# A change to a kernel

A Trainium2 kernel in Tile for eight cores. Each change is traced through the code before it is run; then its result is given, and at the end why.

## The inputs

From the reference program:

~~~python
kernel_name = 'mk_decoder_preln_d1_seqx_r8_5b6403'
~~~

The reference program's inputs, by name, type and shape, before any split over the cores:

~~~text
x: bfloat16 [32, 128, 128]
ctx_1024: bfloat16 [32, 77, 128]
L0_attn_Wq: bfloat16 [128, 128]
L0_attn_bq: bfloat16 [128]
L0_attn_Wk: bfloat16 [128, 128]
L0_attn_bk: bfloat16 [128]
L0_attn_Wv: bfloat16 [128, 128]
L0_attn_bv: bfloat16 [128]
L0_attn_Wp: bfloat16 [128, 128]
L0_attn_bp: bfloat16 [128]
L0_xattn_Wq: bfloat16 [128, 128]
L0_xattn_bq: bfloat16 [128]
L0_xattn_Wk: bfloat16 [128, 128]
L0_xattn_bk: bfloat16 [128]
L0_xattn_Wv: bfloat16 [128, 128]
L0_xattn_bv: bfloat16 [128]
L0_xattn_Wo: bfloat16 [128, 128]
L0_xattn_bo: bfloat16 [128]
L0_ffn_Wg: bfloat16 [128, 8]
L0_ffn_bg: bfloat16 [8]
L0_ffn_W1: bfloat16 [8, 128, 512]
L0_ffn_b1: bfloat16 [8, 512]
L0_ffn_W2: bfloat16 [8, 512, 128]
L0_ffn_b2: bfloat16 [8, 128]
L0_ffn_gamma: bfloat16 [128]
L0_ffn_beta: bfloat16 [128]
~~~

## The kernel

This version passes the check below.

~~~python
import numpy as np
import ml_dtypes
from contextlib import ExitStack
from concourse import bass, mybir
from concourse.libnrt import (
    PhysicalAddress,
    get_dma_mask_from_physical,
    logical_to_physical_core_id,
)
BF = mybir.dt.bfloat16
F32 = mybir.dt.float32
ACT = mybir.ActivationFunctionType
OP = mybir.AluOpType
AX = mybir.AxisListType
ET = mybir.EngineType
SHARD = ("core_a", "core_b", "hbm")
PSUM = bass.MemoryType.PSUM
NK = 77
VW = 56
SC = float(1.0 / np.sqrt(8.0))
def input_shard_spec():
    return {"x": (SHARD, None, None), "ctx_1024": (SHARD, None, None)}
def _consts():
    d = np.arange(128)
    inv = 1.0 / 10000.0 ** (np.arange(0, 8, 2, dtype=np.float32) / 8)
    fr = np.arange(128, dtype=np.float32)[None, :] * inv[(d % 8) // 2][:, None]
    cos = np.cos(fr)
    sin = np.sin(fr) * np.where(d % 2 == 0, -1.0, 1.0)[:, None]
    f32 = np.concatenate([cos, sin], axis=1).astype(np.float32)
    mask = np.zeros((128, 4, 128), np.float32)
    for j in range(4):
        mask[(d % 32) // 8 == j, j, :] = 1.0
    bf = np.concatenate([np.eye(128, dtype=np.float32), mask.reshape(128, 512)], axis=1)
    return f32, bf.astype(ml_dtypes.bfloat16)
def kernel(tc, ins, outs):
    nc = tc.nc
    out = outs[0]
    f32c, bfc = _consts()
    d_f32 = nc.inline_tensor(f32c, name="c_f32")
    d_bf = nc.inline_tensor(bfc, name="c_bf")
    P = lambda s: "L0_" + s
    with ExitStack() as ctx:
        cpool = ctx.enter_context(tc.tile_pool(name="const", bufs=1))
        wk = ctx.enter_context(tc.tile_pool(name="work", bufs=2))
        hp = ctx.enter_context(tc.tile_pool(name="hid", bufs=3))
        ps_s = ctx.enter_context(tc.tile_pool(name="ps_s", bufs=2, space=PSUM))
        ps_m = ctx.enter_context(tc.tile_pool(name="ps_m", bufs=3, space=PSUM))
        ps_w = ctx.enter_context(tc.tile_pool(name="ps_w", bufs=1, space=PSUM))
        ctx.enter_context(tc.manual_schedule())
        def ct(name, shape, dt=BF):
            return cpool.tile(shape, dt, name=name)
        def mps(shape, dt=F32):
            return ps_m.tile(shape, dt, name="mp", tag="mp")
        sp = nc.sync
        xb = ct("xb", [128, 4, 128])
        cb = ct("cb", [128, 640])
        cf = ct("cf", [128, 256], F32)
        ident = cb[:, 0:128]
        mask4 = cb[:, 128:640].rearrange("p (j t) -> p j t", j=4)
        cosT, sinT = cf[:, 0:128], cf[:, 128:256]
        ones = ct("ones", [128, 256])
        nc.vector.memset(ones[:], 1.0)
        nhalf = ct("nhalf", [128, 2], F32)
        nc.vector.memset(nhalf[:], -0.5)
        eps = ct("eps", [128, 1], F32)
        nc.vector.memset(eps[:], 1e-5)
        rows = ct("rows", [128, 10, 128])
        BQ, BK, BQS, BKS, BV, BP, CQ, CK, CV, CO = range(10)
        nc.gpsimd.memset(rows[:], 0.0)
        xv = ins["x"][:, :, :].rearrange("b t d -> t b d")
        sp.dma_start(out=xb[:, 0:2, :], in_=xv[:, 0:2, :])
        sp.dma_start(out=xb[:, 2:4, :], in_=xv[:, 2:4, :])
        sp.dma_start(out=cb[:], in_=d_bf[:, :])
        def loadw(name, key, eng=sp):
            t = ct(name, [128, 128])
            eng.dma_start(out=t[:], in_=ins[P(key)][:, :])
            return t
        def loadrow(i, key, eng=sp):
            eng.dma_start(out=rows[0:1, i, :], in_=ins[P(key)][None, :])
        wq = loadw("wq", "attn_Wq")
        wkk = loadw("wk", "attn_Wk")
        loadrow(BQ, "attn_bq")
        loadrow(BK, "attn_bk")
        sp.dma_start(out=cf[:], in_=d_f32[:, :])
        wv = loadw("wv", "attn_Wv")
        loadrow(BV, "attn_bv")
        cx = ct("cx", [NK, 4, 128])
        sp.dma_start(out=cx[:], in_=ins["ctx_1024"][:, :, :].rearrange("b k d -> k b d"))
        w2r = ct("w2r", [128, 4, 128])
        WK2, WV2, WQ2, WO2 = range(4)
        def loadx(i, key):
            sp.dma_start(out=w2r[:, i, :], in_=ins[P("xattn_" + key)][:, :])
        loadx(WK2, "Wk")
        loadx(WV2, "Wv")
        loadx(WQ2, "Wq")
        loadx(WO2, "Wo")
        loadrow(CK, "xattn_bk")
        loadrow(CV, "xattn_bv")
        wp = loadw("wp", "attn_Wp")
        loadrow(BP, "attn_bp")
        loadrow(CQ, "xattn_bq")
        loadrow(CO, "xattn_bo")
        xp = ct("xp", [128, 2, 2, 128])
        for p in range(2):
            sp.dma_start(
                out=xp[:, p],
                in_=ins["x"][2 * p : 2 * p + 2, :, :].flatten().rearrange("(t i d) -> t i d", i=2, d=128),
            )
        w1 = ct("w1", [128, 8, 512])
        wl = ct("wl", [128, 8, 512])
        wg = ct("wg", [128, 8])
        wgl = ct("wgl", [128, 8])
        w2 = ct("w2", [128, 8, 4, 128])
        b2 = ct("b2", [128, 2, 128])
        gam = ct("gam", [128, 128])
        bet = ct("bet", [128, 128])
        nc.gpsimd.memset(b2[:], 0.0)
        W1 = ins[P("ffn_W1")]
        sp.dma_start(out=wg[0:127, :], in_=ins[P("ffn_Wg")][0:127, :])
        sp.dma_start(out=wg[127:128, :], in_=ins[P("ffn_bg")][None, :])
        sp.dma_start(out=wgl[:], in_=ins[P("ffn_Wg")][127:128, :].to_broadcast([128, 8]))
        sp.dma_start(out=w1[0:127, :, :], in_=W1[:, 0:127, :].rearrange("e d h -> d e h"))
        sp.dma_start(out=w1[127:128, :, :], in_=ins[P("ffn_b1")][:, :].unsqueeze(0))
        sp.dma_start(
            out=wl[:], in_=W1[:, 127:128, :].rearrange("e o h -> o e h").to_broadcast([128, 8, 512])
        )
        sp.dma_start(
            out=w2[:], in_=ins[P("ffn_W2")][:, :, :].rearrange("e (c p) d -> p e c d", p=128)
        )
        for b in range(2):
            sp.dma_start(out=b2[8 * b : 8 * b + 8, b, :], in_=ins[P("ffn_b2")][:, :])
        sp.dma_start(out=gam[:], in_=ins[P("ffn_gamma")][None, :].to_broadcast([128, 128]))
        sp.dma_start(out=bet[:], in_=ins[P("ffn_beta")][None, :].to_broadcast([128, 128]))
        onesp = ct("onesp", [128, VW])
        nc.gpsimd.memset(onesp[:], 0.0)
        nc.gpsimd.memset(onesp[:, 24:32], 1.0)
        va = ct("va", [128, 4, 16, VW])
        vx = ct("vx", [NK, 4, 16, VW])
        for p in range(2):
            nc.vector.memset(va[:, 2 * p : 2 * p + 2], 0.0)
        xhb = [ct(f"xhb{p}", [128, 2, 128]) for p in range(2)]
        cbb = [ct(f"cbb{p}", [128, 128]) for p in range(2)]
        every = [ct(f"every{p}", [128, 8, 2, 128]) for p in range(2)]
        wsw = ct("wsw", [128, 2, 128])
        def swap(copy, dst, src):
            o = dst.rearrange("p (c s) -> p c s", s=2)
            v = src.rearrange("p (c s) -> p c s", s=2)
            copy(out=o[:, :, 0], in_=v[:, :, 1])
            copy(out=o[:, :, 1], in_=v[:, :, 0])
        def ln_moments(srcs, mv=None):
            n = len(srcs)
            st = wk.tile([128, n, 6], F32, name="st", tag=f"st{n}")
            if mv is None:
                mv = wk.tile([128, n, 2], F32, name="mv", tag=f"mv{n}", bufs=4)
            for i, src in enumerate(srcs):
                nc.vector.bn_stats(out=st[:, i, :], in_=src)
            for i in range(n):
                nc.vector.bn_aggr(out=mv[:, i, :], in_=st[:, i, :])
            return mv
        def ln_stats(srcs, into=None):
            n = len(srcs)
            mv = ln_moments(srcs, into and into[0])
            ve = wk.tile([128, n], F32, name="ve", tag=f"ve{n}")
            nc.vector.tensor_scalar(
                out=ve[:].unsqueeze(2), in0=mv[:, :, 1:2], scalar1=1e-5, scalar2=None, op0=OP.add
            )
            rs = into[1] if into else wk.tile([128, n], F32, name="rs", tag=f"rs{n}", bufs=4)
            nc.gpsimd.tensor_tensor(out=rs[:], in0=ve[:], in1=nhalf[:, 0:n], op=OP.pow)
            return mv, rs
        def ln_apply(dst, src, mv, rs, i=0):
            nc.vector.tensor_scalar(
                out=dst,
                in0=src,
                scalar1=mv[:, i, 0:1],
                scalar2=rs[:, i : i + 1],
                op0=OP.subtract,
                op1=OP.mult,
            )
        def turn(shape, dt=F32):
            return ps_w.tile(shape, dt, name="wps", tag="wps")
        wps = turn([128, 512])
        def warm(n, rhs=None):
            rhs = cb[:, 0:512] if rhs is None else rhs
            w = rhs.shape[-1]
            for _ in range(n):
                nc.tensor.matmul(wps[:, 512 - w : 512], ones[:, 0:128], rhs, start=True, stop=True)
        flat = lambda t: t.rearrange("p b t -> p (b t)")
        pself = [[ct(f"ps{b}{h}", [128, 8, 128]) for h in range(2)] for b in range(4)]
        pcross = [[ct(f"pc{b}{h}", [NK, 8, 128]) for h in range(2)] for b in range(4)]
        xhT = [ct(f"xhT{p}", [128, 2, 128]) for p in range(2)]
        comb = [ct(f"comb{p}", [128, 2, 8], F32) for p in range(2)]
        acc = [ct(f"acc{p}", [128, 2, 128], F32) for p in range(2)]
        xbt = [ct(f"xbt{p}", [128, 2, 128], F32) for p in range(2)]
        xh = [ct(f"xh{p}", [128, 2, 128], F32) for p in range(2)]
        q2m = [ct(f"q2m{b}", [128, 4, 128]) for b in range(4)]
        xn = [ct(f"xn{p}", [128, 2, 128]) for p in range(2)]
        xt = [ct(f"xt{p}", [128, 2, 128]) for p in range(2)]
        n2 = [ct(f"n2{b}", [128, 128]) for b in range(4)]
        t2 = [ct(f"t2{b}", [128, 128]) for b in range(4)]
        qk = ct("qk", [128, 2, 512])
        qm = ct("qm", [128, 4, 4, 128])
        def ln1(p):
            src = [xb[:, 2 * p + b, :] for b in range(2)]
            mv = ln_moments(src)
            lv = wk.tile([128, 2], F32, name="lv", tag="lv")
            nc.scalar.activation(out=lv[:].unsqueeze(2), in_=mv[:, :, 1:2], func=ACT.Ln, bias=eps[:])
            rs = wk.tile([128, 2], F32, name="rs", tag="rs2", bufs=4)
            nc.scalar.activation(out=rs[:], in_=lv[:], func=ACT.Exp, scale=-0.5)
            sts1[p] = src, mv, rs
        def ln1_apply(p):
            src, mv, rs = sts1[p]
            for b in range(2):
                ln_apply(xn[p][:, b, :], src[b], mv, rs, b)
        def tr1(p):
            pt = mps([128, 2, 128], BF)
            for b in range(2):
                nc.tensor.transpose(pt[:, b, :], xn[p][:, b, :], ident)
            nc.scalar.copy(out=xt[p][:], in_=pt[:])
        def proj(p):
            if p == 0:
                pq = ps_s.tile([128, 4, 256], F32, name="pq", tag="s")
                qs = [pq[:, i, :] for i in range(4)]
                halves = [pq[:, 0:2, :], pq[:, 2:4, :]]
            else:
                halves = [mps([128, 2, 256]) for _ in range(2)]
                qs = [h[:, i, :] for h in halves for i in range(2)]
            for i, (w, r) in enumerate(
                ((wq[:], BQ), (wkk[:], BK), (wsw[:, 0, :], BQS), (wsw[:, 1, :], BKS))
            ):
                nc.tensor.matmul(qs[i], rows[:, r, :], ones[:], start=True, stop=False)
                nc.tensor.matmul(qs[i], w, flat(xt[p][:]), start=False, stop=True)
            return halves
        def rope(p, pq, bs):
            n = len(bs)
            sl = slice(128 * bs[0], 128 * bs[-1] + 128)
            ta = wk.tile([128, 2, n, 128], BF, name="ta", tag=f"ta{n}")
            tb = wk.tile([128, 2, n, 128], BF, name="tb", tag=f"tb{n}")
            for t, i, cs in ((ta, 0, cosT), (tb, 1, sinT)):
                nc.vector.tensor_tensor(
                    out=t[:],
                    in0=pq[i][:, :, sl].rearrange("p i (b t) -> p i b t", b=n),
                    in1=cs.unsqueeze(1).unsqueeze(1).to_broadcast([128, 2, n, 128]),
                    op=OP.mult,
                )
            nc.vector.tensor_tensor(
                out=qk[:, :, 256 * p + sl.start : 256 * p + sl.stop], in0=ta[:].rearrange("p i b t -> p i (b t)"),
                in1=tb[:].rearrange("p i b t -> p i (b t)"), op=OP.add,
            )
            for b in bs:
                nc.vector.tensor_tensor(
                    out=qm[:, 2 * p + b],
                    in0=qk[:, 0:1, 256 * p + 128 * b : 256 * p + 128 * b + 128].to_broadcast([128, 4, 128]),
                    in1=mask4,
                    op=OP.mult,
                )
        def vself(p):
            pv = mps([128, 2, 128])
            for b in range(2):
                nc.tensor.matmul(pv[:, b, :], ones[:, 0:128], rows[:, BV, :], start=True, stop=False)
                nc.tensor.matmul(pv[:, b, :], xt[p][:, b, :], wv[:], start=False, stop=True)
            for b in range(2):
                nc.scalar.copy(out=va[:, 2 * p + b, :, 24:32], in_=pv[:, b, :].rearrange("p (h d) -> p h d", d=8))
        stile = {}
        def smm(i, hf):
            b = i % 4
            if i < 4:
                n, keys, q = 128, qk[:, 1, 128 * b : 128 * b + 128], qm[:, b]
            else:
                n, keys, q = NK, kx[:, b, :], q2m[b][:]
            s = ps_s.tile([128, 2, 512], F32, name="s", tag="s")
            for gg in range(2):
                g = 2 * hf + gg
                nc.tensor.matmul(
                    s[0:n, gg, :],
                    keys[32 * g : 32 * g + 32, :],
                    q[32 * g : 32 * g + 32, :, :].rearrange("p j t -> p (j t)"),
                    start=True,
                    stop=True,
                )
            stile[i, hf] = (s, n)
        def sexp(i, hf):
            s, n = stile.pop((i, hf))
            nc.scalar.activation(
                out=(pself if i < 4 else pcross)[i % 4][hf][:].rearrange("p h t -> p (h t)"),
                in_=s[0:n].rearrange("p a t -> p (a t)"),
                func=ACT.Exp,
                scale=SC,
            )
        def values(po, n, probs, vals):
            for j in range(4):
                for g in range(4):
                    h = 4 * g + j
                    lo = 24 - 8 * j
                    nc.tensor.matmul(
                        po[32 * g : 32 * g + 32, :],
                        onesp[0:n, lo : lo + 32] if vals is None else vals[:, h, lo : lo + 32],
                        probs[h // 8][:, h % 8, :],
                        start=j == 0,
                        stop=j == 3,
                    )
        ots = ct("ots", [128, 4, 128])
        otc = ct("otc", [128, 4, 128])
        sts = [None] * 8
        sts1 = {}
        po = {}
        def fill(ap, n):
            w = ap.shape[-1]
            for _ in range(n):
                nc.tensor.matmul(ap, ones[:, 0:128], cb[:, 0:w], start=True, stop=True)
        def dens(i):
            if i not in po:
                po[i] = mps([128, 2, 128])
            values(po[i][:, 1], 128 if i < 4 else NK, (pself if i < 4 else pcross)[i % 4], None)
        def vals(i):
            b = i % 4
            pv[i] = po[i][:, 0] if i < 7 else mps([128, 128])[:]
            if i < 4:
                values(pv[i], 128, pself[b], va[:, b])
            else:
                values(pv[i], NK, pcross[b], vx[:, b])
        LIM = 1e17
        low = ct("low", [128, 2, 8], F32)
        high = ct("high", [128, 2, 8], F32)
        nc.gpsimd.memset(low[:, 1], 1.0 / LIM)
        nc.gpsimd.memset(high[:, 0], LIM)
        def norm_ln(i):
            lds[i] = wk.tile([128, 128], F32, name="ld", tag="ld")
            nc.scalar.activation(out=lds[i][:], in_=po[i][:, 1], func=ACT.Ln)
        def norm_exp(i):
            rcs[i] = wk.tile([128, 128], F32, name="rc", tag="rc")
            nc.scalar.activation(out=rcs[i][:], in_=lds.pop(i)[:], func=ACT.Exp, scale=-1.0)
        def norm_mul(i):
            ot = ots if i < 4 else otc
            nc.vector.tensor_tensor(out=ot[:, i % 4, :], in0=pv.pop(i), in1=rcs.pop(i)[:], op=OP.mult)
        def spans(i):
            o = po.pop(i) if i < 7 else po[i]
            nc.vector.tensor_reduce(out=low[:, 0, i : i + 1], in_=o[:, 1], axis=AX.X, op=OP.max)
            nc.vector.tensor_reduce(out=high[:, 1, i : i + 1], in_=o[:, 1], axis=AX.X, op=OP.min)
        def x1(i):
            if i not in xps:
                xps[i] = mps([128, 128])
            x = xps[i]
            nc.tensor.matmul(x[:], ident, xb[:, i, :], start=True, stop=False)
            nc.tensor.matmul(x[:], ones[:, 0:128], rows[:, BP, :], start=False, stop=False)
            nc.tensor.matmul(x[:], ots[:, i, :], wp[:], start=False, stop=True)
            sts[i] = ln_stats([x[:]])
        def x2a(p):
            x = xps[4 + p] = wps[:, 256 * p : 256 * p + 256].rearrange("t (i d) -> t i d", i=2)
            for k, bias in enumerate((BP, CO)):
                nc.tensor.matmul(
                    x, ones[:, 0:128], rows[:, bias : bias + 1, :].to_broadcast([128, 2, 128]),
                    start=k == 0, stop=False,
                )
            for i in range(2):
                nc.tensor.matmul(x[:, i, :], ident, xp[:, p, i, :], start=False, stop=False)
                nc.tensor.matmul(
                    x[:, i, :], flat(ots[:, 2 * p : 2 * p + 2])[:, i::2], wp[:], start=False, stop=False
                )
        def x2b(p):
            for i in range(2):
                nc.tensor.matmul(
                    xps[4 + p][:, i, :],
                    flat(otc[:, 2 * p : 2 * p + 2])[:, i::2],
                    w2t[:, WO2, :],
                    start=False,
                    stop=i == 1,
                )
        def x2_stats(p, again=False):
            x = xps[4 + p]
            sts[4 + p] = ln_stats([x[:, i, :] for i in range(2)], sts[4 + p] if again else None)
        def tr2(i):
            pts[i] = mps([128, 128], BF)
            nc.tensor.transpose(pts[i][:], n2[i][:], ident)
        def ap3(p):
            for i in range(2):
                ln_apply(xhb[p][:, i, 0:127], xps[4 + p][:, i, 0:127], *sts[4 + p], i)
        def tr3(p):
            if p == 0:
                pts[4] = ups[0, 1][:, 0, 0:128].bitcast(BF).rearrange("p (i t) -> p i t", i=2)
            else:
                pts[5] = mps([128, 2, 128], BF)[:]
            for i in range(2):
                nc.tensor.transpose(pts[4 + p][:, i, :], xhb[p][:, i, :], ident)
        def evac2(i):
            nc.scalar.copy(out=t2[i][:], in_=pts.pop(i)[:])
        def evac3(p):
            (nc.scalar.copy if p == 0 else nc.vector.tensor_copy)(out=xhT[p][:], in_=pts.pop(4 + p))
        def rest(p):
            for i in range(2):
                ln_apply(xh[p][:, i, :], xps[4 + p][:, i, :], *sts[4 + p], i)
        def rest2(p):
            x = xps[4 + p]
            nc.vector.tensor_tensor(
                out=xbt[p][:], in0=x, in1=bet[:].unsqueeze(1).to_broadcast([128, 2, 128]), op=OP.add
            )
        lds = {}
        pv = {}
        rcs = {}
        xps = {}
        pts = {}
        pqs = {}
        def q2(i):
            pqs[i] = mps([128, 1, 128])
            nc.tensor.matmul(pqs[i][:, 0, :], rows[:, CQ, :], ones[:, 0:128], start=True, stop=False)
            nc.tensor.matmul(pqs[i][:, 0, :], w2t[:, WQ2, :], t2[i][:], start=False, stop=True)
        def mask2(i):
            nc.vector.tensor_tensor(
                out=q2m[i][:], in0=pqs.pop(i)[:].to_broadcast([128, 4, 128]), in1=mask4, op=OP.mult
            )
        gts = {}
        def gate_c(p):
            pl = mps([128, 2, 8])
            for b in range(2):
                nc.tensor.matmul(pl[:, b, :], xhT[p][:, b, :], wg[:], start=True, stop=True)
            lg = wk.tile([128, 2, 8], F32, name="lg", tag="lg")
            nc.vector.tensor_copy(out=lg[:], in_=pl[:])
            mx = wk.tile([128, 2, 8], F32, name="mx", tag="mx")
            for b in range(2):
                nc.vector.max(out=mx[:, b, :], in_=lg[:, b, :])
            lc = wk.tile([128, 2, 8], F32, name="lc", tag="lc")
            sel = wk.tile([128, 2, 8], F32, name="sel", tag="sel")
            sm = wk.tile([128, 2, 1], F32, name="sm", tag="sm")
            nc.vector.tensor_tensor(out=sm[:], in0=mx[:, :, 0:1], in1=mx[:, :, 1:2], op=OP.add)
            nc.vector.tensor_tensor(
                out=sel[:], in0=lg[:], in1=mx[:, :, 1:2].to_broadcast([128, 2, 8]), op=OP.is_ge
            )
            nc.vector.scalar_tensor_tensor(
                out=lc[:], in0=sm[:].to_broadcast([128, 2, 8]), scalar=-0.5, in1=lg[:], op0=OP.mult, op1=OP.add
            )
            gts[p] = lc, sel
        def gate_t(p):
            lc, sel = gts.pop(p)
            th = wk.tile([128, 2, 8], F32, name="th", tag="th")
            nc.scalar.activation(out=th[:], in_=lc[:], func=ACT.Tanh)
            nc.vector.scalar_tensor_tensor(
                out=th[:], in0=th[:], scalar=1.0, in1=sel[:], op0=OP.add, op1=OP.mult
            )
            nc.vector.tensor_scalar(out=comb[p][:], in0=th[:], scalar1=0.5, scalar2=None, op0=OP.mult)
            nc.vector.tensor_copy(
                out=cbb[p][:, 0:16], in_=comb[p][:].rearrange("p b e -> p (b e)")
            )
        def gate_b(p):
            pt = mps([128, 128], BF)
            nc.tensor.transpose(pt[:], cbb[p][:], ident)
            cT = wk.tile([128, 128], BF, name="cT", tag="cT")
            nc.vector.tensor_copy(out=cT[:], in_=pt[:])
            gts[p] = cT
        def gate_d(p):
            cT = gts.pop(p)
            pb = mps([128, 2, 128])
            nc.tensor.matmul(flat(pb[:]), cT[:], flat(b2[:]), start=True, stop=True)
            nc.vector.tensor_tensor(out=acc[p][:], in0=pb[:], in1=acc[p][:], op=OP.add)
        hts = {}
        ups = {}
        pys = {}
        def up_mm(p, e, between=None):
            if (p, e) not in ups:
                ups[p, e] = ps_s.tile([128, 4, 256], F32, name="hs", tag="s")
            s = ups[p, e]
            for c in range(4):
                nc.tensor.matmul(
                    s[:, c, :], w1[:, e, c * 128 : (c + 1) * 128], flat(xhT[p][:]), start=True, stop=True
                )
                if c == 0 and between:
                    between()
        def up_act(p, e):
            s = ups.pop((p, e))
            hts[p, e] = hp.tile([128, 4, 256], BF, name="hT", tag="hT")
            nc.scalar.activation(
                out=hts[p, e][:].rearrange("p c t -> p (c t)"),
                in_=s[:].rearrange("p c t -> p (c t)"),
                func=ACT.Gelu,
            )
        def up(p, e):
            up_mm(p, e)
            up_act(p, e)
        def up_halves(e):
            up_mm(1, e)
            s = ups.pop((1, e))
            for b in range(2):
                hts[1, e, b] = hp.tile([128, 4, 128], BF, name="hTh", tag=f"hTh{b}", bufs=1)
                nc.scalar.activation(out=hts[1, e, b][:], in_=s[:, :, 128 * b : 128 * b + 128], func=ACT.Gelu)
        def down_half(e, b):
            whole = hts.get((1, e))
            hT = hts[1, e, b][:] if whole is None else whole[:, :, 128 * b : 128 * b + 128]
            if (e, b) == (5, 1):
                py = turn([128, 128])
            elif (e, b) == (6, 0):
                py = ps_s.tile([128, 128], F32, name="pyl", tag="s")
            else:
                py = mps([128, 128])
            for c in range(4):
                nc.tensor.matmul(py[:], hT[:, c, :], w2[:, e, c, :], start=c == 0, stop=c == 3)
            nc.vector.scalar_tensor_tensor(
                out=acc[1][:, b, :], in0=py[:], scalar=comb[1][:, b, e : e + 1], in1=acc[1][:, b, :],
                op0=OP.mult, op1=OP.add,
            )
        def up_parts(p, e):
            hts[p, e] = hp.tile([128, 4, 256], BF, name="hT", tag="hT")
            ss = []
            for c in range(4):
                if c % 2 == 0:
                    ss.append(mps([128, 2, 256]))
                nc.tensor.matmul(
                    ss[-1][:, c % 2, :], w1[:, e, c * 128 : (c + 1) * 128], flat(xhT[p][:]), start=True, stop=True
                )
            for k, s in enumerate(ss):
                nc.scalar.activation(out=hts[p, e][:, 2 * k : 2 * k + 2, :], in_=s[:], func=ACT.Gelu)
        def last():
            for e in (5, 6, 7):
                for b in range(2):
                    down_half(e, b)
            mv = ln_moments([acc[1][:, b, :] for b in range(2)])
            lv = wk.tile([128, 2], F32, name="lv", tag="lv")
            rs = wk.tile([128, 2], F32, name="rs", tag="rs2", bufs=4)
            for b in range(2):
                nc.scalar.activation(out=lv[:, b : b + 1], in_=mv[:, b, 1:2], func=ACT.Ln, bias=eps[:])
            for b in range(2):
                nc.scalar.activation(out=rs[:, b : b + 1], in_=lv[:, b : b + 1], func=ACT.Exp, scale=-0.5)
            z = wk.tile([128, 2, 128], F32, name="z", tag="z")
            for b in range(2):
                nc.vector.scalar_tensor_tensor(
                    out=z[:, b, :], in0=acc[1][:, b, :], scalar=mv[:, b, 0:1], in1=gam[:],
                    op0=OP.subtract, op1=OP.mult,
                )
            for b in range(2):
                nc.vector.scalar_tensor_tensor(
                    out=mine[1][:, b, :], in0=z[:, b, :], scalar=rs[:, b : b + 1], in1=xbt[1][:, b, :],
                    op0=OP.mult, op1=OP.add,
                )
        def down(p, e):
            hT = hts.pop((p, e))
            py = mps([128, 2, 128])
            for b in range(2):
                for c in range(4):
                    nc.tensor.matmul(
                        py[:, b, :],
                        hT[:, c, 128 * b : 128 * b + 128],
                        w2[:, e, c, :],
                        start=c == 0,
                        stop=c == 3,
                    )
            pys[p, e] = py
        def addto(p, e):
            py = pys.pop((p, e))
            for b in range(2):
                nc.vector.scalar_tensor_tensor(
                    out=acc[p][:, b, :],
                    in0=py[:, b, :],
                    scalar=comb[p][:, b, e : e + 1],
                    in1=(xh if e == 0 else acc)[p][:, b, :],
                    op0=OP.mult,
                    op1=OP.add,
                )
        mine = [ct(f"mine{p}", [128, 2, 128]) for p in range(2)]
        def finish(p):
            mv, rs = ln_stats([acc[p][:, b, :] for b in range(2)])
            z = wk.tile([128, 2, 128], F32, name="z", tag="z")
            for b in range(2):
                nc.gpsimd.tensor_scalar(
                    out=z[:, b, :], in0=acc[p][:, b, :], scalar1=mv[:, b, 0:1], scalar2=rs[:, b : b + 1],
                    op0=OP.subtract, op1=OP.mult,
                )
            nc.gpsimd.tensor_tensor(
                out=z[:], in0=z[:], in1=gam[:].unsqueeze(1).to_broadcast([128, 2, 128]), op=OP.mult
            )
            nc.gpsimd.tensor_tensor(out=mine[p][:], in0=z[:], in1=xbt[p][:], op=OP.add)
        def send(p, cc):
            ev = every[p][:]
            for arm in tc.SwitchCoreId([ET.Pool]):
                rank = arm.logical % 8
                node = arm.node_id_4
                base = arm.logical - rank
                phys = [logical_to_physical_core_id(base + r, node, trn_type="TRN2") for r in range(8)]
                if rank == 0:
                    n = sum(bin(get_dma_mask_from_physical(phys[r], phys[0])).count("1") for r in range(1, 8))
                    if p == 0:
                        cc.wait_entry_barrier(synchronizes=[every[0][:], every[1][:]])
                    nc.gpsimd.tensor_copy(out=ev[:, 0], in_=mine[p][:])
                    cc.wait_inc(cc.sems[p], n, acquire=[ev])
                else:
                    pa = PhysicalAddress.from_phys(phys[0], node_id=node)
                    cc.remote_dma(
                        ev[:, rank],
                        mine[p][:],
                        remote_sem=cc.sems[p],
                        pid=pa.pnc,
                        routing_id=pa.rid,
                        dma_engine_mask=get_dma_mask_from_physical(phys[rank], phys[0]),
                    )
        def store(p):
            ov = out[:, :, :].flatten().rearrange("(r q t k) -> q t r k", r=8, q=2, t=128)
            nc.sync.dma_start(out=ov[p], in_=every[p][:].rearrange("t r i d -> t r (i d)"))
        def w1sub(e):
            nc.gpsimd.tensor_tensor(out=w1[0:127, e], in0=w1[0:127, e], in1=wl[0:127, e], op=OP.subtract)
        within = ct("within", [128, 2, 8])
        flag = ct("flag", [1, 1], F32)
        ALL = int(np.float32(128).view(np.int32))
        def guard_cmp():
            nc.vector.tensor_tensor(out=within[:], in0=low[:], in1=high[:], op=OP.is_le)
        def guard_flag():
            pf = mps([1, 16])
            nc.tensor.matmul(
                pf[:], ones[:, 0:1], within[:].rearrange("p a b -> p (a b)"), start=True, stop=True
            )
            nc.vector.tensor_reduce(out=flag[:], in_=pf[:], axis=AX.X, op=OP.min)
        gq = ct("gq", [128, 128])
        gkm = ct("gkm", [128, 4, 128])
        gv = ct("gv", [128, 16, VW])
        gx = ct("gx", [128, 128])
        gd = ct("gd", [128, 2, 4, 128], F32)
        gp = ct("gp", [128, 2, 4, 128])
        def safe_attention(n, q, k, v, probs, o):
            nc.vector.tensor_copy(out=gv[0:n], in_=v)
            nc.vector.tensor_tensor(
                out=gkm[:, :, 0:n], in0=k.to_broadcast([128, 4, n]), in1=mask4[:, :, 0:n], op=OP.mult
            )
            for hf in range(2):
                s = ups[0, hf][:].rearrange("p (a c) t -> p a (c t)", a=2)
                for gg in range(2):
                    g = 2 * hf + gg
                    nc.tensor.matmul(
                        s[:, gg, 0 : 4 * n],
                        q[32 * g : 32 * g + 32, :],
                        gkm[32 * g : 32 * g + 32, :, 0:n],
                        start=True,
                        stop=True,
                    )
                sv = s[:, :, 0 : 4 * n].rearrange("p a (j t) -> p a j t", j=4)
                mx = wk.tile([128, 2, 4, 1], F32, name="gm", tag="gm")
                nc.vector.tensor_reduce(out=mx[:, :, :, 0], in_=sv, axis=AX.X, op=OP.max)
                nc.vector.tensor_tensor(
                    out=gd[:, :, :, 0:n], in0=sv, in1=mx[:].to_broadcast([128, 2, 4, n]), op=OP.subtract
                )
                nc.scalar.activation(out=gd[:, :, :, 0:n], in_=gd[:, :, :, 0:n], func=ACT.Exp, scale=SC)
                den = wk.tile([128, 2, 4, 1], F32, name="gn", tag="gn")
                nc.vector.tensor_reduce(out=den[:, :, :, 0], in_=gd[:, :, :, 0:n], axis=AX.X, op=OP.add)
                nc.vector.reciprocal(out=den[:], in_=den[:])
                nc.vector.tensor_tensor(
                    out=gp[:, :, :, 0:n], in0=gd[:, :, :, 0:n], in1=den[:].to_broadcast([128, 2, 4, n]), op=OP.mult
                )
                pt = mps([128, 8, 128], BF)
                for h in range(8):
                    nc.tensor.transpose(pt[0:n, h, :], gp[:, h // 4, h % 4, 0:n], ident)
                nc.scalar.copy(out=probs[hf][:], in_=pt[0:n])
            po = mps([128, 1, 128])
            values(po[:, 0], n, probs, gv[0:n])
            nc.vector.tensor_copy(out=o, in_=po[:])
        def safe_batch(b):
            at = bass.ds(b * 128, 128)
            one = bass.ds(b, 1)
            nc.vector.tensor_copy(out=gq[:], in_=qk[:, 0, at])
            nc.vector.tensor_copy(out=gx[:], in_=xb[:, one, :])
            safe_attention(128, gq[:], qk[:, 1:2, at], va[:, one], pself[0], ots[:, one, :])
            nc.vector.tensor_copy(out=gq[:], in_=ots[:, one, :])
            x = mps([128, 128])
            nc.tensor.matmul(x[:], ident, gx[:], start=True, stop=False)
            nc.tensor.matmul(x[:], ones[:, 0:128], rows[:, BP, :], start=False, stop=False)
            nc.tensor.matmul(x[:], gq[:], wp[:], start=False, stop=True)
            ln_apply(n2[0][:], x[:], *ln_stats([x[:]]))
            tr2(0)
            evac2(0)
            q2(0)
            nc.vector.tensor_copy(out=gq[:], in_=pqs.pop(0)[:, 0, :])
            safe_attention(NK, gq[:], kx[:, one, :], vx[:, one], pcross[0], otc[:, one, :])
        nc.scalar.preload_act_table_set("natural_log_exp_and_others")
        warm(18, ones[:])
        ln1(0)
        ln1(1)
        ln1_apply(0)
        swap(nc.scalar.copy, wsw[:, 0, :], wq[:])
        swap(nc.scalar.copy, wsw[:, 1, :], wkk[:])
        swap(nc.gpsimd.tensor_copy, rows[:, BQS, :], rows[:, BQ, :])
        swap(nc.gpsimd.tensor_copy, rows[:, BKS, :], rows[:, BK, :])
        tr1(0)
        ln1_apply(1)
        warm(1)
        pq0 = proj(0)
        nc.gpsimd.memset(vx[:], 0.0)
        for p in range(2):
            nc.gpsimd.memset(xhb[p][:, :, 127:128], 1.0)
            nc.gpsimd.memset(cbb[p][:], 0.0)
        for p in range(2):
            nc.gpsimd.memset(every[p][:], 0.0)
        rope(0, pq0, [0])
        tr1(1)
        vself(0)
        pq1 = proj(1)
        rope(0, pq0, [1])
        smm(0, 0)
        sexp(0, 0)
        rope(1, pq1, [0, 1])
        warm(2)
        smm(0, 1)
        sexp(0, 1)
        vself(1)
        smm(1, 0)
        w2t = ct("w2t", [128, 4, 128])
        cxt = ct("cxt", [128, 4, NK])
        kx = ct("kx", [128, 4, NK])
        def ctx_w():
            pt = turn([128, 4, 128], BF)
            for i in range(4):
                nc.tensor.transpose(pt[:, i, :], w2r[:, i, :], ident)
            nc.vector.tensor_copy(out=w2t[:], in_=pt[:])
        def ctx_t():
            pt = turn([128, 4, 80], BF)
            for b in range(4):
                nc.tensor.transpose(pt[:, b, 0:NK], cx[:, b, :], ident[0:NK, 0:NK])
            nc.vector.tensor_copy(out=cxt[:], in_=pt[:, :, 0:NK])
        def ctx_k():
            pk = turn([128, 4, NK])
            nc.tensor.matmul(
                pk[:], rows[:, CK, :], ones[:, 0:NK].unsqueeze(1).to_broadcast([128, 4, NK]), start=True, stop=False
            )
            nc.tensor.matmul(pk[:], w2t[:, WK2, :], cxt[:], start=False, stop=True)
            nc.vector.tensor_copy(out=kx[:], in_=pk[:])
        def ctx_v(bs):
            n = len(bs)
            pv = turn([NK, n, 128])
            for k, b in enumerate(bs):
                nc.tensor.matmul(pv[:, k, :], ones[:, 0:NK], rows[:, CV, :], start=True, stop=False)
                nc.tensor.matmul(pv[:, k, :], cxt[:, b, :], w2t[:, WV2, :], start=False, stop=True)
            nc.vector.tensor_copy(
                out=vx[:, bs[0] : bs[-1] + 1, :, 24:32], in_=pv[:].rearrange("p b (h d) -> p b h d", d=8)
            )
        ctx_w()
        for i in range(1, 9):
            dens(i - 1)
            if i < 7:
                vals(i - 1)
            if 3 <= i <= 6:
                q2(i - 3)
                mask2(i - 3)
            if 2 <= i <= 5:
                ln_apply(n2[i - 2][:], xps[i - 2][:], *sts[i - 2])
            if i < 8:
                smm(i, 1)
                sexp(i, 0)
            if i == 1:
                xps[0] = mps([128, 128])
                fill(xps[0][:], 5)
            if i == 8:
                for e in range(2):
                    ups[0, e] = ps_s.tile([128, 4, 256], F32, name="hs", tag="s")
                tr3(0)
            norm_ln(i - 1)
            if i == 8:
                evac3(0)
            norm_exp(i - 1)
            if i == 8:
                vals(7)
                break
            if i == 7:
                vals(6)
            norm_mul(i - 1)
            if i == 7:
                ap3(0)
            spans(i - 1)
            sexp(i, 1)
            if i < 7:
                if i > 2:
                    wps = turn([128, 512])
                    warm(1)
                smm(i + 1, 0)
            if i == 6:
                x2a(0)
                x2b(0)
                x2_stats(0)
            if 2 <= i <= 5:
                tr2(i - 2)
                evac2(i - 2)
            if i <= 4:
                x1(i - 1)
            if i == 7:
                po[7] = mps([128, 2, 128])
                fill(flat(po[7][:]), 2)
            if i == 1:
                ctx_t()
            if i == 2:
                ctx_k()
            if i in (3, 4):
                ctx_v([2 * i - 6, 2 * i - 5])
            if i == 5:
                warm(2)
            if i == 2:
                nc.gpsimd.tensor_tensor(out=wg[0:127], in0=wg[0:127], in1=wgl[0:127], op=OP.subtract)
            for e in {3: (0,), 4: (1,), 5: (2, 3), 6: (), 7: (4, 5)}.get(i, ()):
                w1sub(e)
        spare = ups[0, 0][:].rearrange("p c t -> p (c t)")[:, 0:512]
        x2a(1)
        spans(7)
        guard_cmp()
        nc.scalar.preload_act_table_set("gelu_and_others")
        up_mm(0, 0, guard_flag)
        norm_mul(7)
        up_mm(0, 1)
        sound = nc.values_load(flag[0:1, 0:1].bitcast(mybir.dt.int32), min_val=0, max_val=ALL)
        with tc.If(sound != ALL):
            nc.scalar.preload_act_table_set("natural_log_exp_and_others")
            with tc.For_i(0, 4, 1) as b:
                safe_batch(b)
            x2a(0)
            x2b(0)
            x2_stats(0, True)
            x2a(1)
            ap3(0)
            tr3(0)
            evac3(0)
            up_mm(0, 0)
            up_mm(0, 1)
            nc.scalar.preload_act_table_set("gelu_and_others")
        w1sub(6)
        w1sub(7)
        gate_c(0)
        up_act(0, 0)
        x2b(1)
        x2_stats(1)
        rest(0)
        up_act(0, 1)
        gate_t(0)
        up_parts(0, 2)
        down(0, 0)
        addto(0, 0)
        up(0, 3)
        up(0, 4)
        down(0, 1)
        addto(0, 1)
        rest(1)
        nc.gpsimd.tensor_copy(out=xhb[1][:, :, 0:127], in_=xh[1][:, :, 0:127])
        down(0, 2)
        addto(0, 2)
        seq = [(0, e) for e in range(8)] + [(1, e) for e in range(8)]
        with tc.collective(
            replica_groups=[list(range(8))], shared_outs=[every[0][:], every[1][:]], sems=2
        ) as cc:
            for i in range(3, 13):
                up(*seq[i + 2])
                if i == 3:
                    gate_b(0)
                if i == 10:
                    gate_b(1)
                if i == 4:
                    tr3(1)
                    evac3(1)
                if i == 12:
                    down_half(4, 0)
                    up_halves(7)
                    down_half(4, 1)
                    break
                down(*seq[i])
                addto(*seq[i])
                if i == 5:
                    gate_c(1)
                if i == 6:
                    gate_t(1)
                    rest2(0)
                if i == 7:
                    gate_d(0)
                    finish(0)
                    send(0, cc)
                    store(0)
                if i == 11:
                    gate_d(1)
                if i == 9:
                    rest2(1)
            nc.scalar.preload_act_table_set("natural_log_exp_and_others")
            last()
            send(1, cc)
        store(1)
~~~

## The check

Each version is built for the chip and then run in the instruction-level simulator with its race detector on. The run must end, and the outputs must be finite and agree with the reference within bounds. A version can fail by a data race, a semaphore race, a deadlock, NaN or inf, wrong values, a read of memory that it has not written, or a refusal by the build. The simulator fills memory that was never written with NaN and refuses most reads of bytes that still belong to an earlier tile. Tile gives a tile its slot at its first write; tiles of one tag take their slots in the order in which the code first writes them, while other ready work may be reordered; a deadlock over slots is found when the kernel is built.

## Change 1, to the kernel above

~~~diff
--- before.py
+++ after.py
@@ -157,11 +157,11 @@
             for i in range(n):
                 nc.vector.bn_aggr(out=mv[:, i, :], in_=st[:, i, :])
             return mv
-        def ln_stats(srcs, into=None):
+        def ln_stats(srcs, into=None, eng=nc.vector):
             n = len(srcs)
             mv = ln_moments(srcs, into and into[0])
             ve = wk.tile([128, n], F32, name="ve", tag=f"ve{n}")
-            nc.vector.tensor_scalar(
+            eng.tensor_scalar(
                 out=ve[:].unsqueeze(2), in0=mv[:, :, 1:2], scalar1=1e-5, scalar2=None, op0=OP.add
             )
             rs = into[1] if into else wk.tile([128, n], F32, name="rs", tag=f"rs{n}", bufs=4)
@@ -554,7 +554,7 @@
                 )
         mine = [ct(f"mine{p}", [128, 2, 128]) for p in range(2)]
         def finish(p):
-            mv, rs = ln_stats([acc[p][:, b, :] for b in range(2)])
+            mv, rs = ln_stats([acc[p][:, b, :] for b in range(2)], None, nc.gpsimd)
             z = wk.tile([128, 2, 128], F32, name="z", tag="z")
             for b in range(2):
                 nc.gpsimd.tensor_scalar(
@@ -773,8 +773,7 @@
             if i <= 4:
                 x1(i - 1)
             if i == 7:
-                po[7] = mps([128, 2, 128])
-                fill(flat(po[7][:]), 2)
+                x2a(1)
             if i == 1:
                 ctx_t()
             if i == 2:
@@ -788,7 +787,6 @@
             for e in {3: (0,), 4: (1,), 5: (2, 3), 6: (), 7: (4, 5)}.get(i, ()):
                 w1sub(e)
         spare = ups[0, 0][:].rearrange("p c t -> p (c t)")[:, 0:512]
-        x2a(1)
         spans(7)
         guard_cmp()
         nc.scalar.preload_act_table_set("gelu_and_others")
@@ -838,7 +836,7 @@
                 up(*seq[i + 2])
                 if i == 3:
                     gate_b(0)
-                if i == 10:
+                if i == 8:
                     gate_b(1)
                 if i == 4:
                     tr3(1)
@@ -854,15 +852,16 @@
                     gate_c(1)
                 if i == 6:
                     gate_t(1)
-                    rest2(0)
+                    gate_d(0)
                 if i == 7:
-                    gate_d(0)
                     finish(0)
                     send(0, cc)
                     store(0)
+                if i == 9:
+                    gate_d(1)
+                if i == 10:
+                    rest2(0)
                 if i == 11:
-                    gate_d(1)
-                if i == 9:
                     rest2(1)
             nc.scalar.preload_act_table_set("natural_log_exp_and_others")
             last()
~~~

### Trace

1. The hunks in order:
   - `ln_stats` gains `eng=nc.vector`, and the `ve` add (SBUF fp32 `[128, n]`) goes to `eng`.
   - `finish` passes `None, nc.gpsimd`.
   - At i == 7, the `po[7]` allocation (tag "mp") and its `fill` go, and `x2a(1)` (right half of `wps`) takes their place.
   - The later `x2a(1)` after the attention loop goes.
   - `gate_b(1)` moves from i == 10 to i == 8.
   - `rest2(0)` (writes `xbt[0]`) moves from i == 6 to i == 10.
   - `gate_d(0)` moves from 7 to 6, `gate_d(1)` from 11 to 9, and `rest2(1)` from 9 to 11.

2. `ln_stats` on GpSimd. Is the operand legal? `in0=mv[:, :, 1:2]` and `out=ve[:]` are `wk` tiles in SBUF, and the scalar is the immediate 1e-5. The Trainium skill's PSUM page bars GpSimd only from PSUM. The other callers (`x1`, `x2_stats`, `safe_batch`) take the default Vector engine, and `bn_stats`/`bn_aggr` stay on `nc.vector`. With `into=None`, `into and into[0]` gives None, so `mv` and `rs` are allocated as before. The following `pow` reads `ve` on the same engine, with the tile dependency covering it. Closed.

3. `po[7]`. Does anything use it before it exists? At i == 8, `dens(7)` runs `if i not in po: po[i] = mps([128, 2, 128])`, which now creates it. `values` then writes `po[7][:, 1]`, and `norm_ln(7)` and `spans(7)` read that half. `vals(7)` takes its own `mps` tile. `po[7][:, 0]` is never read. Of the three "mp" slots, `po[6]` has had its last readers emitted in `norm_mul(6)` and `spans(6)` by then, so the tag is not overcommitted. Closed.

4. `x2a(1)` at i == 7. Does its `start=True` ruin pair 0? It writes `wps[:, 256:512]`, and `x2a(0)`/`x2b(0)` wrote `wps[:, 0:256]` at i == 6, in the same 2 KiB bank. The Trainium skill's PSUM page says that `first_mm` clears bits, not data, and the pair 0 group has already ended with `stop=i == 1`. Its values survive for `rest(0)`. Its inputs `ots[:, 2:4]` come from `norm_mul(2)` and `norm_mul(3)`, at i == 3 and 4. `xp`, `wp` and the rows are loaded. No `turn` follows at i == 7, because `if i < 7` guards it. No other start lands in that bank before `x2b(1)` on the normal path, and the `If` path redoes `x2a(0)`, `x2b(0)`, `x2a(1)` in that order. Closed.

5. The gates.
   - Pair 0: `gate_b(0)` at i == 3 puts `cT` in `gts[0]`. `gate_d(0)` at i == 6 pops it and adds to `acc[0]`, which `addto(0, 0)` first wrote. `addto(0, 7)` at i == 7 comes before `finish(0)`.
   - Pair 1: `gate_c(1)` is at 5, `gate_t(1)` at 6, `gate_b(1)` at 8, `gate_d(1)` at 9. With `seq[8] = (1, 0)`, `addto(1, 0)` runs at i == 8 and writes `acc[1]` from `xh[1]`, so `gate_d(1)` at 9 adds to live data.

   Closed.

6. `rest2(1)` at i == 11. It writes `xbt[1]` from `xps[5]` in `wps`. The next `turn` is `down_half(5, 1)` inside `last()`, after the loop, and the read of `xbt[1]` is also in `last()`. The break comes only at i == 12. Closed.

7. `rest2(0)` at i == 10. Who reads `xbt[0]`, and when? `finish(0)` runs at i == 7 and contains `nc.gpsimd.tensor_tensor(out=mine[p][:], in0=z[:], in1=xbt[p][:], op=OP.add)`. The writers of `xbt` are the lone `nc.vector.tensor_tensor(out=xbt[p][:], ...)` in `rest2`, and its only calls are the two in this loop. Trips by hand:
   - i == 3 to 6: no `rest2` now.
   - i == 7: `finish(0)` reads `xbt[0]`, then `send(0, cc)` ships `mine[0]`.
   - i == 10: `xbt[0]` is written for the first time.

   Could dependency tracking pull the write ahead? The read stands first in the code, so the later write can only be ordered after it. Could another path fill the tile? `xbt` is a `ct` tile with no memset, and the `If` block does not call `rest2`. Not closed: the 256 fp32 values per partition read by GpSimd are bytes nobody has written under that name.

8. Weighing. Steps 2 to 6 close. Step 7 holds on every schedule and every core: `finish(0)` consumes `xbt[0]` three trips before its only write. That tile also has no slot until its first write, so the access is a read of unwritten memory, met before any NaN or stale value could reach `mine[0]` and the output. The forecast is a failure by a read of memory never written; NaN in the output would be its consequence.

Verdict before the run: it reads memory that it has not written, or goes out of bounds (chance of passing: 2 in 100).

### Result

The version read memory that it had not written, or went out of bounds.

~~~text
concourse.bass_interp.WorkerFailure: Worker process crashed during simulation: 1 (exit code 1), 2 (exit code 1), 3 (exit code 1), 4 (exit code 1), 5 (exit code 1), 6 (exit code 1), 7 (exit code 1), 8 (exit code 1)
Worker 1 raised RuntimeError: Attempt to read data for sbuf tensor xbt0_212 (id: 60) accessed memory that's uninitialized
(The other workers' errors are in this exception's `raised`, and on stderr.)
~~~

## Trying a fix

Step 7 found it: worker 1's `xbt0_212` (id: 60) is `xbt[0]`, which `finish(0)` reads at i == 7 while its only writer, `rest2(0)`, was moved to i == 10. The repair must place that write before the read; just ahead of `finish(0)` suffices.

~~~diff
--- before.py
+++ after.py
@@ -855,4 +855,5 @@
                     gate_d(0)
                 if i == 7:
+                    rest2(0)
                     finish(0)
                     send(0, cc)
@@ -860,6 +861,4 @@
                 if i == 9:
                     gate_d(1)
-                if i == 10:
-                    rest2(0)
                 if i == 11:
                     rest2(1)
~~~

`rest2(0)` now writes all of `xbt[0]` before `finish(0)` reads it, and the tile dependency orders GpSimd after Vector. Its source, `wps[:, 0:256]`, still holds pair 0: the next `turn` is in `last()`, and `x2a(1)` and `x2b(1)` write the other half. No tile or slot is added. `rest2(1)` at i == 11 already precedes `last()`. What remains is a fault elsewhere in the change, hidden by the early stop; the traced gate and `po[7]` orders make that unlikely. Chance of passing: 93 in 100.

The patched version passed the check.

The pass confirms that writing `xbt[0]` ahead of `finish(0)` cures the fault, though the patched version was not run on a chip. It adds the order that the sum needs. What it gives up is the late place of `rest2(0)` at i == 10; the change's other moves stay, but no run tested any of them alone. Trip i == 6, where the call first stood, would serve as well.

## Why change 1 failed

The rule comes from the code's order and the check's refusal of unwritten bytes: a tile's write must stand before its read in the code, because tracked dependencies can only place a later write after an earlier read. In the passing kernel, `rest2(0)` in trip 6 stood before `finish(0)` in trip 7 and protected it.

A chip would be harmed as well (not run): by the code, `mine[0]` would be the sum of `z` and whatever SBUF held, and ranks 1 to 7 would send it to rank 0, so the output would be wrong.

The trace in hindsight. Step 7 decided the case by listing the writers of `xbt` and walking trips 3 to 6, 7 and 10.

Step 8's remark that the tile has no slot until its first write follows the rule given with the check, but the run does not test it: the message objects to uninitialized memory and does not show when the slot was given. The conclusion stands without that remark.

The counts hold: 2 × 128 gives 256 fp32 values per partition, and `seq[8]` is `(1, 0)`.

The failing run already shows that the build accepts the GpSimd `ve` add, which step 2 had closed. The patched version keeps that add and the moves of steps 3 to 6, so its pass settles those doubts together for the simulator, on the path that the run took; no printed message shows whether it entered the `If` block of step 4.

To carry over. When a call that writes a tile is moved later in the code, list every reader of that tile and compare trip numbers and, within one trip, the order of the calls; a helper such as `finish` can hide the read.
